# A change to a kernel

A Trainium2 kernel in raw Bass. Each change is traced through the code before it is run; then its result is given, and at the end why.

## The inputs

From the reference program:

~~~python
kernel_name = 'mk_seq_postln_d1_jaxref_r8_7585a3'
~~~

The reference program's inputs, by name, type and shape:

~~~text
L0_attn_x: float32 [4, 512, 256]
L0_attn_Wq: float32 [256, 256]
L0_attn_Wk: float32 [256, 64]
L0_attn_Wv: float32 [256, 64]
L0_attn_Wo: float32 [256, 256]
L0_ffn_gate_w: float32 [16, 256]
L0_ffn_W1: float32 [16, 176, 256]
L0_ffn_W2: float32 [16, 256, 176]
L0_ffn_W3: float32 [16, 176, 256]
L0_ffn_Ws1: float32 [352, 256]
L0_ffn_Ws2: float32 [256, 352]
L0_ffn_Ws3: float32 [352, 256]
~~~

## The kernel

This version passes the check below. Parts that the changes do not touch are left out, as marked.

~~~python
from contextlib import ExitStack
import concourse.bass as bass
from concourse import mybir
F32 = mybir.dt.float32
BF16 = mybir.dt.bfloat16
U32 = mybir.dt.uint32
ALU = mybir.AluOpType
ACT = mybir.ActivationFunctionType
AXX = mybir.AxisListType.X
ds = bass.ds
P = 128
NB, T, D = 4, 512, 256
H, G, HD = 32, 8, 8
GH = H // G
QT = T // P
KC = D // P
NT = NB * T // P
E, I = 16, 176
NE = E + 2
IH = I // 2
PARTS = 3
ROWS = PARTS * PARTS * HD
KROWS = ROWS + PARTS
SLOTS = 2 * G
NEG = -3.0e38
EPS = 1e-5
SCALE = float(HD) ** -0.5
TOPK = 4
TJ = NT * TOPK
TOKENS = NB * T
TILES = (TOKENS * TOPK + E * (P - 1)) // P
HI = TILES + 1
# ... lines 33 to 41 stand in the diff
    k_scr = nc.dram_tensor("k_parts", (NB, PARTS, HD, G, T), BF16, kind="Internal").ap()
    x1_scr = nc.dram_tensor("x1_rows", (TOKENS + P, D), F32, kind="Internal").ap()
    acc = [nc.dram_tensor(f"acc{i}", (TOKENS + P, D), F32, kind="Internal").ap() for i in range(2)]
    with ExitStack() as ctx:
        def sb(name, shape, dt=F32):
            return ctx.enter_context(nc.sbuf_tensor(name, shape, dt))
        def psum(name, shape):
            return ctx.enter_context(nc.psum_tensor(name, shape, F32))
        def sem(name):
            return ctx.enter_context(nc.semaphore(name))
        EARLY = sb("EARLY", [P, KC * TOKENS])
        WQ = EARLY[:, 0:KC * 704].rearrange("p (c n) -> p c n", c=KC)
        COS = EARLY[:, KC * 704:KC * 704 + T]
        SIN = EARLY[:, KC * 704 + T:KC * 704 + 2 * T]
        x1T = EARLY[:, :].rearrange("p (c t) -> p c t", c=KC)
        WO = sb("WO", [P, KC, D])
        GT = sb("GT", [P, KC, E])
        XT = sb("XT", [P, KC * NB * T])
        xT_sb = XT[:, :].rearrange("p (c t) -> p c t", c=KC)
        X1 = XT[:, :].rearrange("p (n d) -> p n d", n=NT)
        QS = sb("QS", [P, SLOTS * GH * T // 2])
        qs = QS[:, :].bitcast(BF16).rearrange("p (s h t) -> p s h t", s=SLOTS, h=GH)
        w2_sb = QS[0:IH, 0:E * 2 * D].rearrange("p (e c d) -> p e c d", e=E, c=2)
        KS = sb("KS", [P, SLOTS, T], BF16)
        w2s_sb = KS[0:IH, 0:G // 2, :].rearrange("p s t -> p (s t)").bitcast(F32).rearrange(
# ... lines 67 to 75 stand in the diff
        PT, at = [], 0
        for k in range(QT):
            PT.append(ATT[:, at:at + GH * (T - P * k)].rearrange("p (h t) -> p h t", h=GH))
            at += GH * (T - P * k)
        PVS = sb("PVS", [P, T])
# ... lines 81 to 93 stand in the diff
        SD = sb("SD", [P, NT])
        RSTD = sb("RSTD", [P, NT])
# ... lines 96 to 110 left out
        XS = [in_att(D) for _ in range(4)]
# ... lines 112 to 114 left out
        GTS = [in_att(2, P, rows=IH) for _ in range(2)]
        XTS = [in_att(KC, P) for _ in range(2)]
# ... lines 117 to 125 left out
        OHLO = in_qs(CH * TOPK, P)
# ... lines 127 to 153 left out
        MB = sb("MB", [P, NT, E], BF16)
# ... lines 155 to 159 left out
        UPPER = sb("UPPER", [P, P], BF16)
        ONES = sb("ONES", [P, P], BF16)
        S1P = [psum(f"S1P{i}", [P, T]) for i in range(2)]
# ... lines 163 to 173 stand in the diff
        proj_ready = sem("proj_ready")
        proj_used = sem("proj_used")
        v_ready = sem("v_ready"); v_used = sem("v_used")
        rot_ready = sem("rot_ready")
        hi_ready = sem("hi_ready")
# ... lines 179 to 185 stand in the diff
        vc_ready = sem("vc_ready"); vc_init = sem("vc_init")
        pv_done = sem("pv_done"); pvs_ready = sem("pvs_ready")
# ... lines 188 to 194 stand in the diff
        zero_ready = sem("zero_ready"); zeroed = sem("zeroed")
        x1T_ready = sem("x1T_ready"); x1T_copied = sem("x1T_copied")
        x1_out = [sem(f"x1_out{b}") for b in range(NB)]; res_out = sem("res_out")
# ... lines 198 to 216 left out
        def load_stacks(eng, b, half):
# ... lines 218 to 226 left out
            eng.dma_start(KS[0:ROWS, s0:s0 + n, :].rearrange("p s t -> p (s t)"), src).then_inc(
                stack[p][half], 16)
        def stacks_here(eng, b, half):
# ... lines 230 to 239 stand in the diff
            ctx0 = CTX[:, 0, :]
            zero = bass.AP(tensor=ctx0.tensor, offset=ctx0.offset, ap=[ctx0.ap[0], [0, NT + 1], ctx0.ap[1]])
# ... lines 242 to 244 left out
            for b in range(NB):
                for m in range(3):
                    u = 3 * b + m
                    sp.wait_ge(lo_ready, u + 1)
# ... lines 249 to 287 stand in the diff
            sp.wait_ge(sh_yused, NT)
            sp.dma_start(acc[0][0:TOKENS, :].rearrange("(t p) d -> p t d", p=P), X1[:, :, :]).then_inc(
# ... lines 290 to 305 left out
        def _(pool):
# ... lines 307 to 313 stand in the diff
                           allow_small_or_imprecise_dtypes=True).then_inc(consts_ready, 1)
            nc.gpsimd.iota(TID1[:, :, :], pattern=[[P, NT], [0, TOPK]], base=1, channel_multiplier=1,
                           allow_small_or_imprecise_dtypes=True).then_inc(consts_ready, 1)
            nc.gpsimd.iota(PADROW[:, :], pattern=[[0, 1]], base=PAD + 1, channel_multiplier=1,
                           allow_small_or_imprecise_dtypes=True).then_inc(consts_ready, 1)
            nc.gpsimd.memset(LOWER16[:, :, :], 0.0).then_inc(consts_ready, 1)
            nc.gpsimd.memset(UPPER[:, :], 0.0).then_inc(consts_ready, 1)
# ... lines 321 to 334 stand in the diff
            nc.gpsimd.affine_select(out=LOWER16[:, :, :], in_=LOWER16[:, :, :], compare_op=ALU.is_ge, fill=1.0,
                                    base=0, pattern=[[-1, E], [1, E]], channel_multiplier=0).then_inc(
# ... lines 337 to 357 stand in the diff
                                        WJ.rearrange("p t j -> p (t j)")[:, c * CH * TOPK:(c + 1) * CH * TOPK]
                                        .unsqueeze(2).broadcast_to([P, CH * TOPK, HI]),
                                        ALU.mult).then_inc(wprod_ready, 1)
# ... lines 361 to 366 left out
            for n in range(TILES + AHEAD):
# ... lines 368 to 374 left out
                if m >= 0:
# ... lines 376 to 378 left out
                    nc.gpsimd.indirect_dma_start(acc[m % 2], bass.IndirectOffsetOnAxis(IDX[:, m:m + 1], 0),
                                                 YS[m % 4], None, compute_op=ALU.add).then_inc(
                                                     acc_done[m % 2], 16)
# ... lines 382 to 409 stand in the diff
                    t = (4 * b + 2 * i) * P
# ... lines 411 to 442 stand in the diff
                    act.wait_ge(sh_g, u - 1)
# ... lines 444 to 478 left out
            for b in range(NB):
                act.wait_ge(var_ready, NB + b + 1)
                nc.scalar.activation(SD[:, 4 * b:4 * b + 4], MV[:, 4 * b:4 * b + 4, 1], ACT.Sqrt,
                                     bias=EPSC[:, 0:1]).then_inc(std_ready, 1)
        @block.tensor
# ... lines 484 to 492 stand in the diff
                        pe.wait_ge(proj_used, 3 * (b - 1) + m + 1)
                    outs = ([(S2P[m][:, 0, :], m * P), (S2P[m][:, 1, :], D + m * P)] if m < 2
                            else [(S1P[0][:, :], 2 * D)])
# ... lines 496 to 502 left out
                for q in range(QT):
                    for c in range(KC):
                        last = nc.tensor.matmul(PVP[:, q * 64:(q + 1) * 64],
                                                xT_sb[:, c, b * T + q * P:b * T + (q + 1) * P],
                                                WQ[:, c, 640:704], start=(c == 0), stop=(c == KC - 1))
# ... lines 508 to 520 stand in the diff
                                     skip_group_check=True)
                nc.tensor.matmul(dst[:, :, w - P:w], IDB[:, :], MQ[:, 0:nh, :], start=False, stop=True,
                                 skip_group_check=True).then_inc(s1_ready, 1)
            def s2_tile(s, slot, k):
                kt, h0, nh = S2[k]
                w = T - P * kt
                pe.wait_ge(exp_done, s * S2_TILES + k + 1)
                per = T // w if kt >= 2 else 1
# ... lines 529 to 586 stand in the diff
                        for c in range(KC):
                            last = nc.tensor.matmul(banks[i][:, (2 * t + c) * P:(2 * t + c + 1) * P],
# ... lines 589 to 625 stand in the diff
                t, e = divmod(u, 2)
# ... lines 627 to 752 left out
        def _(dve):
            steps = [0]
            def link(ins, wait=True):
                steps[0] += 1
# ... lines 757 to 831 stand in the diff
                for k in range(4):
# ... lines 833 to 846 stand in the diff
                    if u >= 2:
# ... lines 848 to 852 left out
            def unit_out(t):
                dve.wait_ge(sh_y, 2 * t + 2)
                dve.wait_ge(x1_out[t // 4], 16)
                nc.vector.tensor_tensor(X1[:, t, :], YP[t % 2][:, 0:D], X1[:, t, :], ALU.add).then_inc(
                    sh_yused, 1)
# ... lines 858 to 864 stand in the diff
            own = GS.unsqueeze(3).broadcast_to([P, NT, 4, 4])
# ... lines 866 to 1000 left out
            for b in range(NB):
# ... lines 1002 to 1004 left out
                for k in range(4):
                    link(nc.vector.bn_stats(ST[:, k, :], X1[:, 4 * b + k, :]), False)
                dve.wait_ge(dve_step, steps[0])
                for k in range(4):
# ... lines 1009 to 1015 stand in the diff
                    link(nc.vector.tensor_scalar(X1[:, t, :], X1[:, t, :], MV[:, t, 0:1], RSTD[:, t:t + 1],
                                                 ALU.subtract, ALU.mult), False)
# ... lines 1018 to 1021 left out
    half = HD // 2
# ... lines 1023 to 1038 left out
    wqkv = np.concatenate([wq, halves_swapped(wq), wk, halves_swapped(wk), wv], axis=1)
# ... lines 1040 to 1042 left out
    w2 = np.concatenate([np.asarray(L0_ffn_W2), np.asarray(L0_ffn_Ws2).reshape(D, 2, I).transpose(1, 0, 2)])
    w2 = w2.transpose(2, 0, 1).reshape(2, IH, NE, D).transpose(1, 2, 0, 3)
# ... lines 1045 to 1056 left out
~~~

## The check

Each version is built for the chip and then run in the instruction-level simulator with its race detector on. The run must end, and the outputs must be finite and agree with the reference within bounds. A version can fail by a data race, a semaphore race, a deadlock, NaN or inf, wrong values, a read of memory that it has not written, or a refusal by the build. The simulator fills memory that was never written with NaN and refuses most reads of bytes that still belong to an earlier tile. The race detector takes semaphore waits and drains, with what follows from them, as order. Queue order serves between TensorE's matmuls and transposes, except in the row-tile case below; on another engine it does not order a compute instruction's write after an earlier compute instruction's read, whatever the distance. It also counts as data races, when nothing orders them, two engines on one PSUM bank and 32-partition quadrant, reads included; two matmuls from different row tiles of one tiling mode into one bank and quadrant; and two Pool instructions in which different Q7 cores both read or both write the same 16 partitions, the cores being counted from each operand's start partition. A wait on an engine's compute instruction covers its earlier compute instructions. Most reads of SBUF or PSUM bytes last written under another tensor's name are refused, padding included.

## Change 1, to the kernel above

~~~diff
--- before.py
+++ after.py
@@ -33,9 +33,11 @@
 PAD = TOKENS
 UNITS = 2 * NT
 CH = 4
+UB = 4
 S1_TILES = 12
 S2_TILES = 6
 S1 = [(0, 0, 2), (0, 2, 2), (1, 0, 2), (1, 2, 2)] + [(q, h, 1) for q in (2, 3) for h in range(GH)]
+EXPS = (2, 4, 5, 6)
 S2 = [(0, 0, 2), (0, 2, 2), (1, 0, 2), (1, 2, 2), (2, 0, 4), (3, 0, 4)]
 def program(nc, x, xT, wqkv, wo, cos, sin, gateT, w13, w2, out):
     q_scr = nc.dram_tensor("q_parts", (NB, PARTS, HD, H, T), BF16, kind="Internal").ap()
@@ -67,9 +69,9 @@
             "p (e c d) -> p e c d", e=2, c=2)
         W13 = sb("W13", [P, KC * NE * 2 * I])
         w13_sb = W13[:, :].rearrange("p (c e n) -> p c e n", c=KC, e=NE)
-        rope_t = W13[:, 0:2 * 4 * T].rearrange("p (u k t) -> p u k t", u=2, k=4)
-        parts = W13[:, 2 * 4 * T:2 * 4 * T + 2 * PARTS * T // 2].bitcast(BF16).rearrange(
-            "p (u a t) -> p u a t", u=2, a=PARTS)
+        rope_t = W13[:, 0:UB * 4 * T].rearrange("p (u k t) -> p u k t", u=UB, k=4)
+        parts = W13[:, UB * 4 * T:UB * 4 * T + UB * PARTS * T // 2].bitcast(BF16).rearrange(
+            "p (u a t) -> p u a t", u=UB, a=PARTS)
         VA = sb("VA", [P, NT, G * HD])
         VC = sb("VC", [P, QT, 32])
         ATT = sb("ATT", [P, GH * sum(T - P * k for k in range(QT))])
@@ -81,13 +83,13 @@
         RC = sb("RC", [P, QT, GH])
         CTX = sb("CTX", [P, QT, D])
         NM = sb("NM", [P, QT, H])
-        NR = sb("NR", [P, 2, QT, H])
-        NS = sb("NS", [P, QT, PARTS, H], BF16)
-        MR = sb("MR", [PARTS * H, T], BF16)
+        NR = sb("NR", [P, 2, QT, H // 2])
+        NS = sb("NS", [P, 2, QT, PARTS, H // 2], BF16)
+        MR = sb("MR", [PARTS * H // 2, 2, T], BF16)
+        SEL = sb("SEL", [P, GH, HD + 1])
         IDF = sb("IDF", [P, P])
         IDB = sb("IDB", [P, P], BF16)
         MQ = sb("MQ", [P, GH, P], BF16)
-        MK = sb("MK", [P, GH, P], BF16)
         EPSC = sb("EPSC", [P, 1])
         ST = sb("ST", [P, QT, 6])
         MV = sb("MV", [P, NT, 2])
@@ -163,11 +165,14 @@
         S2P = [psum(f"S2P{i}", [P, 2, T]) for i in range(2)]
         PVP = psum("PVP", [P, T])
         MIS = psum("MIS", [P, T])
+        CTXP = MIS[:, 0:QT * GH * (HD + 1)].rearrange("p (q j n) -> p q j n", q=QT, j=GH)
+        MRP = MIS[:, T // 2:T].bitcast(BF16)
+        S1P6 = [S1P[0][:, :], S1P[1][:, :]] + [S2P[i][:, j, :] for i in range(2) for j in range(2)]
         HP = [S2P[0][:, i, :] for i in range(2)]
         TGP = [S2P[1][:, i, :] for i in range(2)]
         YP = [S1P[i] for i in range(2)]
         TXP = [PVP, MIS]
-        ld_x = sem("ld_x"); ld_w = sem("ld_w"); ld_tab = sem("ld_tab")
+        ld_x = [sem(f"ld_x{b}") for b in range(NB)]; ld_wq = sem("ld_wq"); ld_w = sem("ld_w"); ld_tab = sem("ld_tab")
         ld_res = sem("ld_res"); ld_w13 = sem("ld_w13"); ld_w2 = sem("ld_w2")
         consts_ready = sem("consts_ready")
         ones_ready = sem("ones_ready")
@@ -179,7 +184,7 @@
         rest1_ready = sem("rest1_ready")
         mid_ready = sem("mid_ready")
         lo_ready = sem("lo_ready")
-        scr_done = [sem("scr_done0"), sem("scr_done1")]
+        scr_done = [sem(f"scr_done{i}") for i in range(UB)]
         stack = [[sem(f"stack{p}{h}") for h in range(2)] for p in range(2)]
         s1_ready = sem("s1_ready"); s1_free = sem("s1_free")
         s2_ready = sem("s2_ready"); exp_done = sem("exp_done")
@@ -188,7 +193,8 @@
         ctxT_ready = sem("ctxT_ready"); norm_done = sem("norm_done")
         dve_step = sem("dve_step")
         ns_ready = sem("ns_ready"); mrT_ready = sem("mrT_ready"); mr_ready = sem("mr_ready")
-        mrow = [sem("mrow0"), sem("mrow1")]
+        mrow = [[sem(f"mrow{p}{h}") for h in range(2)] for p in range(2)]
+        sel_done = sem("sel_done")
         oproj_ready = sem("oproj_ready"); oproj_used = sem("oproj_used")
         var_ready = sem("var_ready"); std_ready = sem("std_ready")
         x1_ready = sem("x1_ready")
@@ -230,10 +236,14 @@
             eng.wait_ge(stack[b % 2][half], 64 * (b // 2 + 1))
         @block.sync
         def _(sp):
-            sp.dma_start(WQ, wqkv.rearrange("(c p) n -> p c n", p=P)).then_inc(ld_w, 16)
-            sp.dma_start(xT_sb, xT.rearrange("(c p) t -> p c t", p=P)).then_inc(ld_x, 16)
+            sp.dma_start(WQ, wqkv.rearrange("(c p) n -> p c n", p=P)).then_inc(ld_wq, 16)
+            xT_rows = xT.rearrange("(c p) t -> p c t", p=P)
+            sp.dma_start(xT_sb[:, :, 0:T], xT_rows[:, :, 0:T]).then_inc(ld_x[0], 16)
             sp.dma_start(COS, cos).then_inc(ld_tab, 16)
             sp.dma_start(SIN, sin).then_inc(ld_tab, 16)
+            for b in range(1, NB):
+                sp.dma_start(xT_sb[:, :, b * T:(b + 1) * T], xT_rows[:, :, b * T:(b + 1) * T]).then_inc(
+                    ld_x[b], 16)
             sp.dma_start(WO[:, :, :], wo.rearrange("(c p) n -> p c n", p=P)).then_inc(ld_w, 16)
             sp.dma_start(GT[:, :, :], gateT.rearrange("(c p) n -> p c n", p=P)).then_inc(ld_w, 16)
             sp.wait_ge(zero_ready, 1)
@@ -249,39 +259,45 @@
                     for a in range(PARTS):
                         if m < 2:
                             sp.dma_start(q_scr[b, a, :, m * 16:(m + 1) * 16, :].rearrange("d h t -> h d t"),
-                                         parts[:, u % 2, a, :]).then_inc(scr_done[u % 2], 16)
+                                         parts[:, u % UB, a, :]).then_inc(scr_done[u % UB], 16)
                         else:
                             sp.dma_start(k_scr[b, a].rearrange("d h t -> h d t"),
-                                         parts[0:64, u % 2, a, :]).then_inc(scr_done[u % 2], 16)
+                                         parts[0:64, u % UB, a, :]).then_inc(scr_done[u % UB], 16)
                 if b == 0:
                     sp.wait_ge(ones_ready, 1)
                 if b < 2:
-                    for par in range(2):
-                        sp.wait_ge(scr_done[par], 48 * len([u for u in range(3 * b + 3) if u % 2 == par]))
+                    for i in range(3):
+                        u = 3 * b + i
+                        sp.wait_ge(scr_done[u % UB], 48 * (u // UB + 1))
                     load_stacks(sp, b, 0)
                     load_stacks(sp, b, 1)
-            for par in range(2):
-                sp.wait_ge(scr_done[par], 48 * 6)
+            for i in range(UB):
+                sp.wait_ge(scr_done[i], 48 * 3 * NB // UB)
             sp.wait_ge(v_ready, NB)
             sp.dma_start(XT[:, :].rearrange("p (n d) -> p n d", n=NT // 2), x_tiles).then_inc(ld_res, 16)
             sp.dma_start(w13_sb, w13.rearrange("(c p) e n -> p c e n", p=P)).then_inc(ld_w13, 16)
-            for b in range(NB):
-                sp.wait_ge(mr_ready, b + 1)
+            def maxima_out(b, half):
+                sp.wait_ge(mr_ready, 2 * b + half + 1)
+                s0 = (b % 2) * G + half * G // 2
                 for a in range(PARTS):
-                    sp.dma_start(qs[ROWS + a:ROWS + a + 1, (b % 2) * G:(b % 2 + 1) * G, :, :].rearrange(
-                        "p s h t -> p (s h) t"), MR[a * H:(a + 1) * H, :]).then_inc(mrow[b % 2], 16)
-                if b >= 1:
-                    sp.wait_ge(x1_ready, b)
-                    sp.dma_start(x1_scr[(b - 1) * T:b * T, :].rearrange("(t p) d -> p t d", p=P),
-                                 X1[:, 4 * b - 4:4 * b, :]).then_inc(x1_out[b - 1], 16)
-                if b < 2:
-                    for half in range(2):
+                    sp.dma_start(qs[ROWS + a:ROWS + a + 1, s0:s0 + G // 2, :, :].rearrange(
+                        "p s h t -> p (s h) t"), MR[a * H // 2:(a + 1) * H // 2, half, :]).then_inc(
+                            mrow[b % 2][half], 16)
+            for half in range(2):
+                maxima_out(0, half)
+            for b in range(NB - 1):
+                for half in range(2):
+                    if b < 2:
                         sp.wait_ge(s2_ready, S2_TILES * (8 * b + 4 * (half + 1)))
                         load_stacks(sp, b + 2, half)
-                if b == 2:
-                    sp.wait_ge(s2_ready, S2_TILES * 3 * G)
-                    sp.dma_start(w2_sb, w2[:, 0:E, :, :]).then_inc(ld_w2, 16)
-                    sp.dma_start(w2s_sb, w2[:, E:NE, :, :]).then_inc(ld_w2, 16)
+                    maxima_out(b + 1, half)
+            sp.wait_ge(s2_ready, S2_TILES * 3 * G)
+            sp.dma_start(w2_sb, w2[:, 0:E, :, :]).then_inc(ld_w2, 16)
+            sp.dma_start(w2s_sb, w2[:, E:NE, :, :]).then_inc(ld_w2, 16)
+            for b in range(NB - 1):
+                sp.wait_ge(x1_ready, b + 1)
+                sp.dma_start(x1_scr[b * T:(b + 1) * T, :].rearrange("(t p) d -> p t d", p=P),
+                             X1[:, 4 * b:4 * b + 4, :]).then_inc(x1_out[b], 16)
             sp.wait_ge(x1_ready, NB)
             sp.dma_start(x1_scr[3 * T:4 * T, :].rearrange("(t p) d -> p t d", p=P),
                          X1[:, 12:16, :]).then_inc(x1_out[3], 16)
@@ -307,7 +323,6 @@
             nc.gpsimd.memset(IDF[:, :], 0.0).then_inc(consts_ready, 1)
             nc.gpsimd.memset(IDB[:, :], 0.0).then_inc(consts_ready, 1)
             nc.gpsimd.memset(MQ[:, :, :], 0.0).then_inc(consts_ready, 1)
-            nc.gpsimd.memset(MK[:, :, :], 0.0).then_inc(consts_ready, 1)
             nc.gpsimd.memset(EPSC[:, :], EPS).then_inc(consts_ready, 1)
             nc.gpsimd.memset(LOWER[:, :, :], 0.0).then_inc(consts_ready, 1)
             nc.gpsimd.iota(IOTA[:, :], pattern=[[1, P]], base=0, channel_multiplier=0,
@@ -321,14 +336,12 @@
             nc.gpsimd.memset(ONES[:, :], 1.0).then_inc(consts_ready, 1)
             nc.gpsimd.memset(VC[:, :, HD + 1:32], 0.0).then_inc(vc_init, 1)
             nc.gpsimd.memset(VC[:, :, HD:HD + 1], 1.0).then_inc(vc_init, 1)
-            pool.wait_ge(consts_ready, 12)
+            pool.wait_ge(consts_ready, 11)
             for m in (IDF, IDB):
                 nc.gpsimd.affine_select(out=m[:, :], in_=m[:, :], compare_op=ALU.not_equal, fill=1.0, base=0,
                                         pattern=[[-1, P]], channel_multiplier=1).then_inc(consts_ready, 1)
             nc.gpsimd.affine_select(out=MQ[:, :, :], in_=MQ[:, :, :], compare_op=ALU.is_ge, fill=NEG, base=0,
                                     pattern=[[0, GH], [-1, P]], channel_multiplier=1).then_inc(consts_ready, 1)
-            nc.gpsimd.affine_select(out=MK[:, :, :], in_=MK[:, :, :], compare_op=ALU.is_ge, fill=NEG, base=0,
-                                    pattern=[[0, GH], [1, P]], channel_multiplier=-1).then_inc(consts_ready, 1)
             nc.gpsimd.affine_select(out=LOWER[:, :, :], in_=LOWER[:, :, :], compare_op=ALU.is_ge, fill=1.0,
                                     base=0, pattern=[[-1, 4], [1, 4]], channel_multiplier=0).then_inc(
                                         consts_ready, 1)
@@ -337,21 +350,29 @@
                                         consts_ready, 1)
             nc.gpsimd.affine_select(out=UPPER[:, :], in_=UPPER[:, :], compare_op=ALU.is_ge, fill=1.0, base=0,
                                     pattern=[[-1, P]], channel_multiplier=1).then_inc(consts_ready, 1)
-            pool.wait_ge(consts_ready, 19)
+            pool.wait_ge(consts_ready, 17)
+            nc.gpsimd.tensor_copy(SEL[:, :, :], IDF[:, :].rearrange("p (j n) -> p j n", j=GH)[:, :, 0:HD + 1]
+                                  ).then_inc(consts_ready, 1)
+            pool.wait_ge(consts_ready, 18)
             nc.gpsimd.memset(KS[64:96, :, :], 1.0).then_inc(ones_ready, 1)
             pool.wait_ge(ones_ready, 1)
             for u in range(3 * NB):
                 n = P if u % 3 < 2 else 64
                 pool.wait_ge(mid_ready, u + 1)
-                nc.gpsimd.tensor_tensor(parts[0:n, u % 2, 2, :], rope_t[0:n, u % 2, 3, :],
-                                        parts[0:n, u % 2, 1, :], ALU.subtract).then_inc(lo_ready, 1)
+                nc.gpsimd.tensor_tensor(parts[0:n, u % UB, 2, :], rope_t[0:n, u % UB, 3, :],
+                                        parts[0:n, u % UB, 1, :], ALU.subtract).then_inc(lo_ready, 1)
             pool.wait_ge(vc_init, 2)
             for b in range(NB):
                 pool.wait_ge(v_used, b + 1)
                 with pool.Fori(0, G) as g:
-                    pool.wait_ge(pv_done, (g + 8 * b) * 4 + 4)
-                    nc.gpsimd.tensor_copy(VC[:, :, 0:HD],
-                                          VA[:, b * QT:(b + 1) * QT, ds(g * HD, HD)]).then_inc(vc_ready, 1)
+                    for kt in range(QT):
+                        pool.wait_ge(exp_done, (g + 8 * b) * S2_TILES + 2 + EXPS[kt])
+                        nc.gpsimd.tensor_copy(VC[:, kt, 0:HD], VA[:, b * QT + kt, ds(g * HD, HD)]).then_inc(
+                            vc_ready, 1)
+                        nc.gpsimd.affine_select(out=PT[kt][:, :, 0:P], in_=PT[kt][:, :, 0:P],
+                                                compare_op=ALU.is_ge, fill=0.0, base=0,
+                                                pattern=[[0, GH], [1, P]], channel_multiplier=-1).then_inc(
+                                                    sel_done, 1)
             for c in range(NT // CH):
                 pool.wait_ge(hi_made, c + 1)
                 nc.gpsimd.tensor_tensor(RH[:, :, HI:2 * HI], OHHI,
@@ -382,28 +403,32 @@
         @block.scalar
         def _(act):
             act.sem_inc(exp_done, 2)
+            def second(u):
+                act.wait_ge(rest1_ready, u + 1)
+                n = P if u % 3 < 2 else 64
+                nc.scalar.activation(parts[0:n, u % UB, 1, :], rope_t[0:n, u % UB, 3, :], ACT.Copy).then_inc(
+                    mid_ready, 1)
             for b in range(NB):
                 for m in range(3):
                     u = 3 * b + m
                     n = P if m < 2 else 64
                     act.wait_ge(rot_ready, u + 1)
-                    if u >= 2:
-                        act.wait_ge(scr_done[u % 2], 48 * (u // 2))
-                    nc.scalar.activation(parts[0:n, u % 2, 0, :], rope_t[0:n, u % 2, 2, :], ACT.Copy).then_inc(
+                    if u >= UB:
+                        act.wait_ge(scr_done[u % UB], 48 * (u // UB))
+                    nc.scalar.activation(parts[0:n, u % UB, 0, :], rope_t[0:n, u % UB, 2, :], ACT.Copy).then_inc(
                         hi_ready, 1)
-                    act.wait_ge(rest1_ready, u + 1)
-                    nc.scalar.activation(parts[0:n, u % 2, 1, :], rope_t[0:n, u % 2, 3, :], ACT.Copy).then_inc(
-                        mid_ready, 1)
+                    if u >= 1:
+                        second(u - 1)
                 act.wait_ge(v_ready, b + 1)
                 nc.scalar.activation(VA[:, b * QT:(b + 1) * QT, :],
                                      PVP[:, 0:QT * G * HD].rearrange("p (q n) -> p q n", q=QT),
                                      ACT.Copy).then_inc(v_used, 1)
-            def maxima_rows(b):
-                act.wait_ge(mrT_ready, b + 1)
+            second(3 * NB - 1)
+            def maxima_rows(b, half):
+                act.wait_ge(mrT_ready, 2 * b + half + 1)
                 if b >= 1:
-                    act.wait_ge(mrow[(b - 1) % 2], 48 * ((b - 1) // 2 + 1))
-                nc.scalar.activation(MR[:, :], MIS[0:PARTS * H, 0:T // 2].bitcast(BF16), ACT.Copy).then_inc(
-                    mr_ready, 1)
+                    act.wait_ge(mrow[(b - 1) % 2][half], 48 * ((b - 1) // 2 + 1))
+                nc.scalar.activation(MR[:, half, :], MRP[0:PARTS * H // 2, :], ACT.Copy).then_inc(mr_ready, 1)
             def copy_x1T(b, banks):
                 act.wait_ge(x1T_ready, b + 1)
                 for i in range(2):
@@ -411,32 +436,54 @@
                     nc.scalar.activation(x1T[:, :, t:t + 2 * P].rearrange("p c (t n) -> p t c n", n=P),
                                          banks[i][:, :].rearrange("p (t c n) -> p t c n", t=2, c=KC),
                                          ACT.Copy).then_inc(x1T_copied, 1)
-            maxima_rows(0)
-            for b in range(NB):
-                with act.Fori(0, G) as g:
-                    s = g + 8 * b
-                    for k, (kt, h0, nh) in enumerate(S2):
-                        act.wait_ge(s2_ready, s * S2_TILES + k + 1)
-                        act.wait_ge(pv_done, s * 4 + kt + 1)
-                        w = T - P * kt
-                        tile = S2P[k % 2][:, :, :]
-                        if nh == 2:
-                            src = tile[:, :, 0:w]
-                            dst = PT[kt][:, h0:h0 + 2, :]
-                        else:
-                            src = tile.rearrange("p a t -> p (a t)")[:, 0:GH * w]
-                            dst = PT[kt].rearrange("p h t -> p (h t)")
-                        nc.scalar.activation(dst, src, ACT.Exp, scale=SCALE).then_inc(exp_done, 1)
-                    act.wait_ge(pv_done, s * 4 + 8)
-                    act.wait_ge(ctxT_ready, s + 1)
-                    nc.scalar.activation(PVS[:, :], PVP[:, :], ACT.Copy).then_inc(pvs_ready, 1)
-                if b < NB - 1:
-                    maxima_rows(b + 1)
-                act.wait_ge(var_ready, b + 1)
-                nc.scalar.activation(SD[:, 4 * b:4 * b + 4], MV[:, 4 * b:4 * b + 4, 1], ACT.Sqrt,
-                                     bias=EPSC[:, 0:1]).then_inc(std_ready, 1)
-                if b >= 1:
-                    copy_x1T(b - 1, S1P)
+            def exps(s, k):
+                kt, h0, nh = S2[k]
+                act.wait_ge(s2_ready, s * S2_TILES + k + 1)
+                act.wait_ge(pv_done, s * 4 + kt + 1)
+                w = T - P * kt
+                tile = S2P[k % 2][:, :, :]
+                if nh == 2:
+                    src = tile[:, :, 0:w]
+                    dst = PT[kt][:, h0:h0 + 2, :]
+                else:
+                    src = tile.rearrange("p a t -> p (a t)")[:, 0:GH * w]
+                    dst = PT[kt].rearrange("p h t -> p (h t)")
+                nc.scalar.activation(dst, src, ACT.Exp, scale=SCALE).then_inc(exp_done, 1)
+            def group(s, last=False):
+                for k in range(2, S2_TILES):
+                    exps(s, k)
+                if not last:
+                    exps(s + 1, 0)
+                act.wait_ge(pv_done, s * 4 + 8)
+                act.wait_ge(ctxT_ready, s + 1)
+                nc.scalar.activation(PVS[:, :], PVP[:, :], ACT.Copy).then_inc(pvs_ready, 1)
+                if not last:
+                    exps(s + 1, 1)
+            for half in range(2):
+                maxima_rows(0, half)
+            nc.scalar.preload_act_table(ACT.Exp)
+            exps(0, 0)
+            exps(0, 1)
+            for b in range(NB - 1):
+                with act.Fori(8 * b, 8 * b + 6) as s:
+                    group(s)
+                maxima_rows(b + 1, 0)
+                with act.Fori(8 * b + 6, 8 * b + 8) as s:
+                    group(s)
+                maxima_rows(b + 1, 1)
+            last = 8 * (NB - 1)
+            with act.Fori(last, last + 2) as s:
+                group(s)
+            act.wait_ge(var_ready, NB - 1)
+            nc.scalar.activation(SD[:, 0:4 * NB - 4], MV[:, 0:4 * NB - 4, 1], ACT.Sqrt,
+                                 bias=EPSC[:, 0:1]).then_inc(std_ready, 1)
+            nc.scalar.preload_act_table(ACT.Exp)
+            with act.Fori(last + 2, last + 7) as s:
+                group(s)
+            group(last + 7, last=True)
+            act.wait_ge(var_ready, NB)
+            nc.scalar.activation(SD[:, 4 * NB - 4:4 * NB], MV[:, 4 * NB - 4:4 * NB, 1], ACT.Sqrt,
+                                 bias=EPSC[:, 0:1]).then_inc(std_ready, 1)
             def unit(u):
                 act.wait_ge(sh_h, u + 1)
                 if u >= 2:
@@ -484,9 +531,9 @@
         def _(pe):
             pe.sem_inc(pv_done, 4)
             pe.sem_inc(ctxT_ready, 1)
-            pe.wait_ge(ld_w, 48)
-            pe.wait_ge(ld_x, 16)
+            pe.wait_ge(ld_wq, 16)
             for b in range(NB):
+                pe.wait_ge(ld_x[b], 16)
                 toks = slice(b * T, (b + 1) * T)
                 for m in range(3):
                     if b >= 1:
@@ -508,13 +555,14 @@
                 last.then_inc(v_ready, 1)
             pe.wait_ge(proj_used, 3 * NB)
             pe.wait_ge(v_used, NB)
-            pe.wait_ge(consts_ready, 19)
+            pe.wait_ge(consts_ready, 18)
             pe.wait_ge(ones_ready, 1)
-            def s1_tile(s, slot, k):
+            pe.wait_ge(ld_w, 32)
+            def s1_tile(s, slot, k, banks=S1P):
                 q, h0, nh = S1[k]
                 w = P * (q + 1)
-                pe.wait_ge(s1_free, s * S1_TILES + k + 1)
-                dst = S1P[k % 2][:, 0:nh * w].rearrange("p (h k) -> p h k", h=nh)
+                pe.wait_ge(s1_free, s * S1_TILES + (k + 7 - len(banks)))
+                dst = banks[k % len(banks)][:, 0:nh * w].rearrange("p (h k) -> p h k", h=nh)
                 for h in range(nh):
                     nc.tensor.matmul(dst[:, h, :], qs[0:ROWS, ds(slot, 1), h0 + h, q * P:(q + 1) * P],
                                      KS[0:ROWS, ds(slot, 1), 0:w], start=(h == 0), stop=True,
@@ -529,58 +577,68 @@
                 for a in range(max(1, nh // per)):
                     hs = slice(h0 + a * per, h0 + (a + 1) * per)
                     dst = S2P[k % 2][:, a, 0:per * w].rearrange("p (h q) -> p h q", h=per)
-                    nc.tensor.matmul(dst, KS[0:KROWS, ds(slot, 1), kt * P:(kt + 1) * P],
-                                     qs[0:KROWS, ds(slot, 1), hs, kt * P:T], start=True, stop=True,
-                                     skip_group_check=True)
-                    last = nc.tensor.matmul(dst[:, :, 0:P], IDB[:, :], MK[:, 0:per, :], start=False, stop=True,
-                                            skip_group_check=True)
+                    last = nc.tensor.matmul(dst, KS[0:KROWS, ds(slot, 1), kt * P:(kt + 1) * P],
+                                            qs[0:KROWS, ds(slot, 1), hs, kt * P:T], start=True, stop=True)
                 last.then_inc(s2_ready, 1)
             def pv(s, kt):
-                pe.wait_ge(exp_done, s * S2_TILES + 2 + (2, 4, 5, 6)[kt])
-                if kt == 0:
-                    pe.wait_ge(vc_ready, s + 1)
+                pe.wait_ge(sel_done, s * 4 + kt + 1)
+                pe.wait_ge(vc_ready, s * 4 + kt + 1)
                 for j in range(GH):
                     last = nc.tensor.matmul(PVP[32 * j:32 * j + 32, kt * P:T], VC[:, kt, :], PT[kt][:, j, :],
                                             start=(kt == 0), stop=(kt == QT - 1))
                 last.then_inc(pv_done, 1)
-            def group(b, g, with_s1):
+            def group(b, g, with_next=True):
                 s = g + 8 * b
                 slot = g + 8 * (b % 2)
                 nxt = g + 8 * ((b + 1) % 2)
                 def fill(*ks):
-                    if with_s1:
+                    if b < NB - 1:
                         for k in ks:
                             s1_tile(s + 8, nxt, k)
-                s2_tile(s, slot, 0)
+                def ahead(k):
+                    if with_next:
+                        s2_tile(s + 1, slot + 1 if not (isinstance(g, int) and g == G - 1)
+                                else 8 * ((b + 1) % 2), k)
                 fill(0)
-                s2_tile(s, slot, 1)
-                fill(1, 2)
                 s2_tile(s, slot, 2)
+                fill(1)
+                s2_tile(s, slot, 3)
+                fill(2)
+                pv(s, 0)
                 fill(3)
-                pv(s, 0)
-                s2_tile(s, slot, 3)
-                fill(4, 5)
                 s2_tile(s, slot, 4)
+                fill(4)
                 pv(s, 1)
-                fill(6, 7)
+                fill(5)
                 s2_tile(s, slot, 5)
+                fill(6)
+                ahead(0)
+                fill(7)
                 pv(s, 2)
                 fill(8, 9)
                 pv(s, 3)
-                fill(10, 11)
+                fill(10)
+                ahead(1)
+                fill(11)
                 pe.wait_ge(pvs_ready, s + 1)
                 pe.wait_ge(norm_done, s + 1)
                 for q in range(QT):
-                    last = nc.tensor.matmul(MIS[:, q * P:(q + 1) * P], PVS[:, q * P:(q + 1) * P], IDF[:, :],
-                                            is_transpose=True, start=True, stop=True)
+                    last = nc.tensor.matmul(CTXP[:, q, :, :].rearrange("p j n -> p (j n)"),
+                                            PVS[:, q * P:(q + 1) * P],
+                                            SEL[:, :, :].rearrange("p j n -> p (j n)"), start=True, stop=True,
+                                            skip_group_check=True)
                 last.then_inc(ctxT_ready, 1)
-            def maxima(b):
-                pe.wait_ge(ns_ready, b + 1)
+            def maxima(b, half):
+                pe.wait_ge(ns_ready, 2 * b + half + 1)
+                if half or b:
+                    pe.wait_ge(mr_ready, 2 * b + half)
                 for q in range(QT):
                     last = nc.tensor.transpose(
-                        MIS[0:PARTS * H, q * P // 2:(q + 1) * P // 2].bitcast(BF16),
-                        NS[:, q, :, :].rearrange("p a h -> p (a h)"), IDB[:, :])
+                        MRP[0:PARTS * H // 2, q * P:(q + 1) * P],
+                        NS[:, half, q, :, :].rearrange("p a h -> p (a h)"), IDB[:, :])
                 last.then_inc(mrT_ready, 1)
+            def rows_here(b, half):
+                pe.wait_ge(mrow[b % 2][half], 48 * (b // 2 + 1))
             def transpose_x1(b, banks):
                 for i in range(2):
                     for t in range(2):
@@ -589,37 +647,60 @@
                                                     X1[:, 4 * b + 2 * i + t, c * P:(c + 1) * P], IDF[:, :],
                                                     is_transpose=True, start=True, stop=True)
                 last.then_inc(x1T_ready, 1)
-            for half in range(2):
-                stacks_here(pe, 0, half)
-                with pe.Fori(4 * half, 4 * half + 4) as g:
+            for g0, n in ((0, 4), (4, 2), (6, 2)):
+                if g0 != 6:
+                    stacks_here(pe, 0, g0 // 4)
+                else:
+                    maxima(0, 0)
+                with pe.Fori(g0, g0 + n) as g:
                     for k in range(S1_TILES):
-                        s1_tile(g, g, k)
-            maxima(0)
-            pe.wait_ge(mr_ready, 1)
+                        s1_tile(g, g, k, S1P6)
+            maxima(0, 1)
+            rows_here(0, 0)
+            s2_tile(0, 0, 0)
+            s2_tile(0, 0, 1)
             for b in range(NB):
-                pe.wait_ge(mrow[b % 2], 48 * (b // 2 + 1))
-                for half in range(2):
-                    if b < NB - 1:
-                        stacks_here(pe, b + 1, half)
-                    with pe.Fori(4 * half, 4 * half + 4) as g:
-                        group(b, g, b < NB - 1)
+                more = b < NB - 1
+                if more:
+                    stacks_here(pe, b + 1, 0)
+                with pe.Fori(0, 2) as g:
+                    group(b, g)
+                rows_here(b, 1)
+                with pe.Fori(2, 4) as g:
+                    group(b, g)
+                if more:
+                    stacks_here(pe, b + 1, 1)
+                else:
+                    pe.wait_ge(x1_ready, NB - 1)
+                    transpose_x1(0, S1P)
+                with pe.Fori(4, 6) as g:
+                    group(b, g)
+                if more:
+                    maxima(b + 1, 0)
+                else:
+                    pe.wait_ge(x1T_copied, 2)
+                    transpose_x1(1, S1P)
+                group(b, 6)
+                if more:
+                    rows_here(b + 1, 0)
+                else:
+                    pe.wait_ge(x1T_copied, 4)
+                    transpose_x1(2, S1P)
+                group(b, 7, with_next=more)
+                if not more:
+                    pe.wait_ge(x1T_copied, 6)
+                pe.wait_ge(s1_free, S1_TILES * G * min(b + 2, NB) + 6)
                 pe.wait_ge(norm_done, 8 * b + 9)
                 for hd in range(KC):
-                    pe.wait_ge(oproj_used, 2 * b + hd + 1)
                     for q in range(2):
                         for c in range(KC):
-                            last = nc.tensor.matmul(PVP[:, q * D:(q + 1) * D],
+                            last = nc.tensor.matmul(S1P[hd][:, q * D:(q + 1) * D],
                                                     CTX[:, 2 * q + c, hd * P:(hd + 1) * P], WO[:, c, :],
                                                     start=(c == 0), stop=(c == KC - 1))
                     last.then_inc(oproj_ready, 1)
-                if b < NB - 1:
-                    maxima(b + 1)
-                    pe.wait_ge(mr_ready, b + 2)
-                pe.wait_ge(oproj_used, 2 * b + 3)
-                if b >= 1:
-                    pe.wait_ge(s1_free, S1_TILES * G * min(b + 2, NB) + 2)
-                    transpose_x1(b - 1, S1P)
-                    pe.wait_ge(x1T_copied, 2 * b)
+                    if hd == 0 and more:
+                        maxima(b + 1, 1)
+                pe.wait_ge(oproj_used, 2 * b + 2)
             pe.wait_ge(ld_w13, 16)
             pe.wait_ge(ld_w2, 32)
             def unit_h(u):
@@ -757,75 +838,80 @@
                 ins.then_inc(dve_step, 1)
                 if wait:
                     dve.wait_ge(dve_step, steps[0])
-            dve.sem_inc(s1_free, 2)
+            dve.sem_inc(s1_free, 6)
             dve.sem_inc(norm_done, 1)
-            dve.sem_inc(oproj_used, 1)
             nc.vector.memset(CTX[:, 0, :], 0.0).then_inc(zero_ready, 1)
             dve.wait_ge(ld_tab, 32)
-            for b in range(NB):
-                for m in range(3):
-                    u = 3 * b + m
-                    dve.wait_ge(proj_ready, u + 1)
-                    if u >= 2:
-                        dve.wait_ge(lo_ready, u - 1)
-                    n = P if m < 2 else 64
-                    t1, t2, rot, rest = (rope_t[0:n, u % 2, k, :] for k in range(4))
-                    if m < 2:
-                        straight, swapped, sn = S2P[m][:, 0, :], S2P[m][:, 1, :], SIN
-                    else:
-                        straight, swapped, sn = S1P[0][0:64, :], S1P[0][64:128, :], SIN[64:128, :]
-                    link(nc.vector.tensor_tensor(t1, straight, COS[0:n, :], ALU.mult), False)
-                    link(nc.vector.tensor_tensor(t2, swapped, sn, ALU.mult))
-                    dve.sem_inc(proj_used, 1)
-                    nc.vector.tensor_tensor(rot, t1, t2, ALU.add).then_inc(rot_ready, 1)
-                    dve.wait_ge(hi_ready, u + 1)
-                    nc.vector.tensor_tensor(rest, rot, parts[0:n, u % 2, 0, :], ALU.subtract).then_inc(
-                        rest1_ready, 1)
-            def s1_max(s, g, k):
+            def rest(u):
+                n = P if u % 3 < 2 else 64
+                dve.wait_ge(hi_ready, u + 1)
+                nc.vector.tensor_tensor(rope_t[0:n, u % UB, 3, :], rope_t[0:n, u % UB, 2, :],
+                                        parts[0:n, u % UB, 0, :], ALU.subtract).then_inc(rest1_ready, 1)
+            for u in range(3 * NB):
+                m = u % 3
+                dve.wait_ge(proj_ready, u + 1)
+                if u >= UB:
+                    dve.wait_ge(lo_ready, u - UB + 1)
+                n = P if m < 2 else 64
+                t1, t2, rot = (rope_t[0:n, u % UB, k, :] for k in range(3))
+                if m < 2:
+                    straight, swapped, sn = S2P[m][:, 0, :], S2P[m][:, 1, :], SIN
+                else:
+                    straight, swapped, sn = S1P[0][0:64, :], S1P[0][64:128, :], SIN[64:128, :]
+                link(nc.vector.tensor_tensor(t1, straight, COS[0:n, :], ALU.mult), False)
+                link(nc.vector.tensor_tensor(t2, swapped, sn, ALU.mult))
+                dve.sem_inc(proj_used, 1)
+                nc.vector.tensor_tensor(rot, t1, t2, ALU.add).then_inc(rot_ready, 1)
+                if u >= 1:
+                    rest(u - 1)
+            rest(3 * NB - 1)
+            def s1_max(s, g, k, banks=S1P):
                 q, h0, nh = S1[k]
                 w = P * (q + 1)
                 dve.wait_ge(s1_ready, s * S1_TILES + k + 1)
                 nc.vector.tensor_reduce(NM[:, q, ds(g * GH + h0, nh)],
-                                        S1P[k % 2][:, 0:nh * w].rearrange("p (h k) -> p h k", h=nh),
+                                        banks[k % len(banks)][:, 0:nh * w].rearrange("p (h k) -> p h k", h=nh),
                                         AXX, ALU.max, negate=True).then_inc(s1_free, 1)
-            def split_maxima(b):
-                dve.wait_ge(s1_free, S1_TILES * 8 * (b + 1) + 2)
-                link(nc.vector.tensor_copy(NS[:, :, 0, :], NM[:, :, :]))
-                link(nc.vector.tensor_tensor(NR[:, 0, :, :], NM[:, :, :], NS[:, :, 0, :], ALU.subtract))
-                link(nc.vector.tensor_copy(NS[:, :, 1, :], NR[:, 0, :, :]))
-                link(nc.vector.tensor_tensor(NR[:, 1, :, :], NR[:, 0, :, :], NS[:, :, 1, :], ALU.subtract))
-                nc.vector.tensor_copy(NS[:, :, 2, :], NR[:, 1, :, :]).then_inc(ns_ready, 1)
-            with dve.Fori(0, G) as g:
-                for k in range(S1_TILES):
-                    s1_max(g, g, k)
-            split_maxima(0)
+            def split_maxima(b, half):
+                dve.wait_ge(s1_free, S1_TILES * (8 * b + 4 * half + 4) + 6)
+                if b >= 1:
+                    dve.wait_ge(mrT_ready, 2 * (b - 1) + half + 1)
+                nm = NM[:, :, half * H // 2:(half + 1) * H // 2]
+                ns = NS[:, half, :, :, :]
+                link(nc.vector.tensor_copy(ns[:, :, 0, :], nm))
+                link(nc.vector.tensor_tensor(NR[:, 0, :, :], nm, ns[:, :, 0, :], ALU.subtract))
+                link(nc.vector.tensor_copy(ns[:, :, 1, :], NR[:, 0, :, :]))
+                link(nc.vector.tensor_tensor(NR[:, 1, :, :], NR[:, 0, :, :], ns[:, :, 1, :], ALU.subtract))
+                nc.vector.tensor_copy(ns[:, :, 2, :], NR[:, 1, :, :]).then_inc(ns_ready, 1)
+            for half in range(2):
+                with dve.Fori(4 * half, 4 * half + 4) as g:
+                    for k in range(S1_TILES):
+                        s1_max(g, g, k, S1P6)
+                split_maxima(0, half)
             dve.wait_ge(ld_res, 16)
             dve.wait_ge(zeroed, 48)
             ctx_v = CTX[:, :, :].rearrange("p q (g j d) -> p q g j d", g=G, j=GH)
-            mis_v = MIS[:, :].rearrange("p (q j n) -> p q j n", q=QT, j=GH)
-            for b in range(NB):
-                rc0 = steps[0]
-                with dve.Fori(0, G) as g:
+            def groups(b, g0, n):
+                with dve.Fori(g0, g0 + n) as g:
                     s = g + 8 * b
                     if b < NB - 1:
                         for k in range(S1_TILES):
                             s1_max(s + 8, g, k)
                     dve.wait_ge(ctxT_ready, s + 2)
-                    nc.vector.reciprocal(RC[:, :, :], mis_v[:, :, :, HD]).then_inc(dve_step, 1)
-                    dve.wait_ge(dve_step, g + (rc0 + 1))
+                    nc.vector.reciprocal(RC[:, :, :], CTXP[:, :, :, HD]).then_inc(dve_step, 1)
+                    dve.wait_ge(dve_step, g + (steps[0] + 1 - g0))
                     nc.vector.tensor_tensor(ctx_v[:, :, ds(g, 1), :, :].rearrange("p q g j d -> p q (g j) d"),
-                                            mis_v[:, :, :, 0:HD],
+                                            CTXP[:, :, :, 0:HD],
                                             RC[:, :, :].unsqueeze(3).broadcast_to([P, QT, GH, HD]),
                                             ALU.mult).then_inc(norm_done, 1)
-                steps[0] += G
-                if b < NB - 1:
-                    split_maxima(b + 1)
+                steps[0] += n
+            def residual(b):
                 for hd in range(KC):
                     dve.wait_ge(oproj_ready, 2 * b + hd + 1)
                     t = 4 * b + 2 * hd
-                    nc.vector.tensor_tensor(X1[:, t:t + 2, :], PVP[:, :].rearrange("p (q d) -> p q d", q=2),
+                    nc.vector.tensor_tensor(X1[:, t:t + 2, :], S1P[hd][:, :].rearrange("p (q d) -> p q d", q=2),
                                             X1[:, t:t + 2, :], ALU.add).then_inc(oproj_used, 1)
-                dve.wait_ge(oproj_used, 2 * b + 3)
+                dve.wait_ge(oproj_used, 2 * b + 2)
                 for k in range(4):
                     link(nc.vector.bn_stats(ST[:, k, :], X1[:, 4 * b + k, :]), False)
                 dve.wait_ge(dve_step, steps[0])
@@ -833,14 +919,41 @@
                     link(nc.vector.bn_aggr(MV[:, 4 * b + k, :], ST[:, k, :]), False)
                 dve.wait_ge(dve_step, steps[0])
                 dve.sem_inc(var_ready, 1)
-                dve.wait_ge(std_ready, b + 1)
-                link(nc.vector.reciprocal(RSTD[:, 4 * b:4 * b + 4], SD[:, 4 * b:4 * b + 4]))
-                for k in range(4):
-                    t = 4 * b + k
+            def normalise(b):
+                for t in range(4 * b, 4 * b + 4):
                     link(nc.vector.tensor_scalar(X1[:, t, :], X1[:, t, :], MV[:, t, 0:1], RSTD[:, t:t + 1],
                                                  ALU.subtract, ALU.mult), False)
                 dve.wait_ge(dve_step, steps[0])
                 dve.sem_inc(x1_ready, 1)
+            def copy_x1T(b):
+                dve.wait_ge(x1T_ready, b + 1)
+                for i in range(2):
+                    t = (4 * b + 2 * i) * P
+                    nc.vector.tensor_copy(x1T[:, :, t:t + 2 * P].rearrange("p c (t n) -> p t c n", n=P),
+                                          S1P[i][:, :].rearrange("p (t c n) -> p t c n", t=2, c=KC)).then_inc(
+                                              x1T_copied, 1)
+            for b in range(NB - 1):
+                for half in range(2):
+                    groups(b, 4 * half, 4)
+                    split_maxima(b + 1, half)
+                residual(b)
+            b = NB - 1
+            groups(b, 0, 2)
+            dve.wait_ge(std_ready, 1)
+            link(nc.vector.reciprocal(RSTD[:, 0:4 * b], SD[:, 0:4 * b]))
+            for i in range(b):
+                normalise(i)
+            groups(b, 2, 2)
+            copy_x1T(0)
+            groups(b, 4, 2)
+            copy_x1T(1)
+            groups(b, 6, 1)
+            copy_x1T(2)
+            groups(b, 7, 1)
+            residual(b)
+            dve.wait_ge(std_ready, 2)
+            link(nc.vector.reciprocal(RSTD[:, 4 * b:4 * b + 4], SD[:, 4 * b:4 * b + 4]))
+            normalise(b)
             def units(u0, u1):
                 for u in range(u0, u1):
                     dve.wait_ge(sh_silu, u + 1)
@@ -858,7 +971,7 @@
             dve.wait_ge(pv_done, 4 * NB * G + 4)
             units(0, 2)
             dve.wait_ge(score_ready, 1)
-            dve.wait_ge(consts_ready, 19)
+            dve.wait_ge(consts_ready, 18)
             sg = SC.rearrange("p t (g k) -> p t g k", g=4)
             link(nc.vector.tensor_reduce(GS, sg, AXX, ALU.max))
             other = GS.unsqueeze(2).broadcast_to([P, NT, 4, 4])
@@ -1009,7 +1122,7 @@
                     link(nc.vector.bn_aggr(MV[:, 4 * b + k, :], ST[:, k, :]), False)
                 dve.wait_ge(dve_step, steps[0])
                 dve.sem_inc(var_ready, 1)
-                dve.wait_ge(std_ready, NB + b + 1)
+                dve.wait_ge(std_ready, 3 + b)
                 link(nc.vector.reciprocal(RSTD[:, ts], SD[:, ts]))
                 for k in range(4):
                     t = 4 * b + k
~~~

### Trace

1. Hunks in order.
   - Constants: `UB = 4`, `EXPS`. `rope_t` and `parts` in W13 go from 2 to 4 buffers.
   - `NR`, `NS`, `MR` are split by half; `SEL` is new; `MK` is gone.
   - `CTXP` (MIS columns 0 to 143), `MRP` (MIS columns 256 to 511) and `S1P6` are new views.
   - `ld_x` per batch, `ld_wq`, `scr_done` x4, `mrow` by parity and half, `sel_done`.
   - SP: xT in four loads, maxima rows sent per half, x1 rows stored later.
   - Pool: `SEL` copy, VC copied per kt, `affine_select` masks PT.
   - ACT: hi and mid skewed; `exps` and `group` run ahead into the next group; `maxima_rows` per half.
   - PE: `ahead` tiles, CTXP product with `SEL`, `maxima` per half, o-proj into S1P, x1 transposes in the last batch.
   - DVE: skewed `rest`, `split_maxima` per half, `groups`, `residual`, `normalise`, `copy_x1T`.

2. W13 space: 4·4·512 = 8192 floats plus 4·3·512/2 = 3072 gives 11264. W13 holds 2·18·352 = 12672, so the views fit.

3. Can a rope buffer be overwritten early? At u=4 DVE writes buffer 0 after `dve.wait_ge(lo_ready, u - UB + 1)` = 1. Pool's lo for u=0 follows `mid_ready`, then `rest1_ready`, then `hi_ready`, so all readers of buffer 0 are done. ACT writes `parts` after `scr_done[0]` >= 48, the three stores of u=0. At u=11 the wait is `scr_done[3]` >= 96, for u=3 and u=7. The skew does not block: `rest(u-1)` needs hi of u-1, which ACT issues before `second(u-2)`. The final SP waits are 48·12//4 = 144 each, which matches three uses.

4. Constants: `MK` takes away one memset and one select. 11 memset/iota increments plus 6 selects make 17, and `SEL` makes 18; PE and DVE wait for 18. `SEL` takes columns 32j to 32j+8 of IDF, so its product with PVS yields rows 32j+n. That is a [128, 36] fp32 result inside one bank, each with `start=True` and nothing accumulated later, so cleared bits do no harm.

5. The run-ahead chain, tried at s=0. `exp_done` starts at 2. PE `ahead(0)` waits 6+0+1 = 7, thus five exps, so tile k=4 has left S2P[0]. `ahead(1)` waits 8, thus six exps, so k=5 has left S2P[1]. ACT `exps(1,0)` waits `pv_done` 5, which is `pv(0,0)`. PVS waits 8, all four pv. PE issues `ahead(1)` before waiting on `pvs_ready`, and ACT's `exps(1,1)` follows PVS. No cycle.

6. Pool: kt=0 waits `exp_done` s·6+4, i.e. exps 0 and 1 of group s. Those exps themselves waited for `pv_done` of group s-1 at that kt, which closes both the VC overwrite and the PT mask. For kt=3 the wait is s·6+8, six exps. PE `pv` waits `sel_done` and `vc_ready` at s·4+kt+1. The select keeps q - k >= 0, the causal half.

7. S1P6: initial `s1_free` is 6, and the wait s·12+k+1 with six banks gives five fewer completed than tiles issued, which is exactly the previous user of bank k%6. With two banks the wait is s·12+k+5, again the previous user, because 6 were preset. Twelve is a multiple of both.

8. Now MIS. CTXP and MRP share one 2 KiB bank. The Trainium skill's page on PSUM says two engines on the same bank and quadrant collide whatever the columns, reads included. MRP uses partitions 0 to 47 (quadrants 0 and 1); CTXP uses all four. So every PE transpose into MRP and every ACT read of it must be ordered against DVE's reads of CTXP. Which waits do this?

9. `maxima(b+1, 1)` runs after `pe.wait_ge(norm_done, 8 * b + 9)`. With the preset of 1 that is 8b+8 normalisations, including group 7, so DVE has finished with CTXP. This half is ordered.

10. `maxima(b+1, 0)` runs straight after `with pe.Fori(4, 6) as g: group(b, g)`. For b=0, group 5 ends with `pe.wait_ge(norm_done, s + 1)` = 6, which is five normalisations, groups 0 to 4. Then PE writes CTXP for group 5 and increments `ctxT_ready` to 7. Next comes `maxima(1, 0)`: `pe.wait_ge(ns_ready, 3)` and `pe.wait_ge(mr_ready, 2)`, then transposes into MRP.

11. Does `ns_ready` 3 imply that DVE has read group 5's CTXP? DVE order is `groups(0, 0, 4)`, `split_maxima(1, 0)`, `groups(0, 4, 4)`. The third `ns_ready` increment precedes group 4, so it says nothing of group 5. `mr_ready` 2 comes from ACT's two initial copies, before any group. Neither wait covers it.

12. DVE in group 5 does `dve.wait_ge(ctxT_ready, s + 2)` = 7, then `reciprocal(RC, CTXP[:, :, :, HD])` and the `tensor_tensor` on CTXP. That wait becomes satisfiable just as PE goes on to the transposes. PE writes partitions 0 to 47 of MIS while DVE reads partitions 0 to 127 of the same bank. The next PE wait on `norm_done` is inside group 6, after the transposes. Nothing orders the pair in either direction.

13. ACT has the same gap: `maxima_rows(1, 0)` waits `mrT_ready` 3 and `mrow[0][0]` 48 before reading MRP, and neither covers DVE, which may still be reading CTXP of group 5. By contrast PE's group 6 write into CTXP is safe against ACT, since it waits `pvs_ready` 7 and ACT's PVS copy for group 6 follows its MR copy.

14. Remaining places. The initial `maxima(0, 0)` precedes any CTXP use. O-proj into S1P waits `s1_free` 12·8·2+6 = 198 for b=0, so all maxima have been read; the next S1 tiles follow `oproj_used` 2b+2. SP issues `maxima_out(b+1, 0)` before its wait for group 7's tiles, so `rows_here(b+1, 0)` does not cycle. In the last batch PE waits `x1_ready` 3 after group 3; DVE normalises after two groups, needing `std_ready` 1, which ACT gives after its two groups. No hang is visible.

15. Weighing: the sequence builds and moves forward as far as printed, through batch 0's group 5. There PE transposes meet DVE's reads of the same PSUM bank with no wait between them, on every schedule as far as ordering goes. The forecast is a data race on MIS between `maxima(b+1, 0)` and DVE's group 5 normalisation, with ACT's MR copy as a second party.

Verdict before the run: it fails with a data race (chance of passing: 6 in 100).

### Result

The version failed with a data race.

~~~text
PsumBankConflict: PSUM bank conflict (core 0): DVE READ(MIS) and the earlier PE WRITE(MIS) both use PSUM bank 7, partitions 0-31, and nothing orders them: the earlier instruction is PE instruction #666 and engine DVE is only synchronized with PE instructions through #662.
Prior Instruction I-3769 :  PE Matmult out=[dt.bfloat16@MIS_set+896:[[1024, 48], [1, 128]]] in=[dt.bfloat16@IDB_set:[[128, 128], [1, 128]], dt.bfloat16@NS_set+144:[[384, 128], [1, 48]]] start_tensor_calc=True stop_tensor_calc=True is_transpose=True tile_size=(128, 64) tile_position=(0, 0)  update:S[mrT_ready]++1
Current Instruction I-8760 : DVE Reciprocal wait:S[ctxT_ready]>=R[DVE_tmp_8757] out=[dt.float32@RC_set:[[16, 128], [1, 16]]] in=[dt.float32@MIS_set+8:[[512, 128], [9, 16]]]  update:S[dve_step]++1
Prior Instruction Traceback:
  File
~~~

## Trying a fix

Steps 10 to 12 found it. PE #666 writes MIS_set+896 from NS_set+144, the fourth transpose of `maxima(b + 1, 0)`; the DVE Reciprocal of group 5's CTXP is ordered only through #662. PE must wait for that group's normalisation, `norm_done` 8b + 7, before transposing.

~~~diff
--- before.py
+++ after.py
@@ -677,4 +677,5 @@
                     group(b, g)
                 if more:
+                    pe.wait_ge(norm_done, 8 * b + 7)
                     maxima(b + 1, 0)
                 else:
~~~

The preset of 1 plus 8b + 6 normalisations gives 8b + 7, so DVE has finished reading group 5's CTXP. ACT's MR copy is then ordered through `mrT_ready`, and group 6's CTXP write follows it through `pvs_ready`. DVE needs only group 5's S1 tiles and `ctxT_ready`, both issued before the wait, so no cycle arises. The other half already waits for 8b + 9. The main risk is a later fault that this one hid, perhaps in left-out lines. Chance of passing: 77 in 100.

The patched version passed the check.

The run confirms that this wait closes the reported pair and that no other fault is found on the simulated path; the patched version was not run on a chip. It cures the fault with a real order and removes no line of the change. It gives up the overlap of PE's half-0 transposes, and of group 6's tiles behind them, with DVE's group 5 normalisation. The wait could also stand inside `maxima` for that half, for the batches after the first.

## Why change 1 failed

The deciding rule, that two engines on one bank and quadrant need an order even in disjoint columns, is in the message and the Trainium skill's PSUM page. Before the change `maxima(b + 1)` ran after `norm_done` 8b + 9, which covered the whole batch. By that page an overlap on a chip raises `PSUM_COLLISION` and spoils data, so the results of a run on a chip could be wrong too; it was not run there.

The trace in hindsight. The forecast before the first run was right, and steps 10 to 12 decided it. Step 13's second party, ACT's copy against DVE's group 5 read, comes from the same missing order and was not reported by the run; in the patched version the transposes, and so ACT's copy, follow that normalisation. The passing run supports the trace on run-ahead, rope buffers and hangs, whose lines the patch leaves alone.

To carry over. When two engines use one PSUM bank and quadrant, whatever the columns, and one use is issued between loop trips, count whether its waits cover the other engine's read of the trip just issued, not only of the one before.
